# A change to a kernel

A Trainium2 kernel in Tile. Each change is traced through the code before it is run; then its result is given, and at the end why.

## The inputs

From the reference program:

~~~python
kernel_name = 'mk_xattn_ffn_d4_seqx_r8_67eef4'
~~~

The reference program's inputs, by name, type and shape:

~~~text
x: float32 [1, 1024, 128]
ctx_1024: float32 [1, 6404, 128]
mask_BxS2_bk0: bool [1, 6404]
L0_xattn_g1: float32 [128]
L0_xattn_b1: float32 [128]
L0_xattn_g2: float32 [128]
L0_xattn_b2: float32 [128]
L0_xattn_Wq: float32 [128, 1024]
L0_xattn_Wkv: float32 [128, 2048]
L0_xattn_Wout: float32 [1024, 128]
L0_ffn_gate_w: float32 [15, 128]
L0_ffn_fc1_w: float32 [15, 256, 128]
L0_ffn_fc1_b: float32 [15, 256]
L0_ffn_geglu_mult: float32 [15, 128]
L0_ffn_fc2_w: float32 [15, 128, 128]
L0_ffn_fc2_b: float32 [15, 128]
L0_ffn_s_fc1_w: float32 [512, 128]
L0_ffn_s_fc1_b: float32 [512]
L0_ffn_s_geglu_mult: float32 [256]
L0_ffn_s_fc2_w: float32 [128, 256]
L0_ffn_s_fc2_b: float32 [128]
L1_xattn_q_w: float32 [128, 128]
L1_xattn_q_b: float32 [128]
L1_xattn_k_w: float32 [128, 128]
L1_xattn_k_b: float32 [128]
L1_xattn_v_w: float32 [128, 128]
L1_xattn_v_b: float32 [128]
L1_xattn_out_w: float32 [128, 128]
L1_xattn_out_b: float32 [128]
L1_ffn_wr: float32 [128, 8]
L1_ffn_br: float32 [8]
L1_ffn_w1: float32 [8, 128, 512]
L1_ffn_b1: float32 [8, 512]
L1_ffn_w2: float32 [8, 512, 128]
L1_ffn_b2: float32 [8, 128]
L2_xattn_Wq: float32 [128, 128]
L2_xattn_Wk: float32 [128, 128]
L2_xattn_Wv: float32 [128, 128]
L2_xattn_Wo: float32 [128, 128]
L2_ffn_gate_w: float32 [512, 128]
L2_ffn_up_w: float32 [512, 128]
L2_ffn_down_w: float32 [128, 512]
L2_ffn_s_in: float32 [1]
L2_ffn_s_in_down: float32 [1]
L3_xattn_Wq: float32 [128, 128]
L3_xattn_bq: float32 [128]
L3_xattn_Wk: float32 [128, 128]
L3_xattn_bk: float32 [128]
L3_xattn_Wv: float32 [128, 128]
L3_xattn_bv: float32 [128]
L3_ffn_router_w: float32 [128, 8]
L3_ffn_w1: float32 [8, 128, 512]
L3_ffn_b1: float32 [8, 512]
L3_ffn_w2: float32 [8, 512, 128]
L3_ffn_b2: float32 [8, 128]
L3_ffn_gamma: float32 [8, 128]
L3_ffn_beta: float32 [8, 128]
~~~

## The kernel

This version passes the check below. Parts that the changes do not touch are left out, as marked.

~~~python
from contextlib import ExitStack
import numpy as np
import concourse.bass as bass
import concourse.tile as tile
from concourse import bass_isa, mybir
from concourse.bass import ds, ts
from concourse.masks import make_identity
F32 = mybir.dt.float32
F32R = mybir.dt.float32r
BF16 = mybir.dt.bfloat16
I32 = mybir.dt.int32
U8 = mybir.dt.uint8
# ... lines 13 to 15 left out
PSUM = bass.MemoryType.PSUM
P = 128
S = 1024
NT = S // P
HALF = 512
D = 128
NC = 6404
NH = 16
MASKED = -1.0e20
def chunks(n, size):
    return [(i, min(size, n - i)) for i in range(0, n, size)]
class Net:
    def __init__(self, ctx, tc, a, out):
        self.tc, self.nc, self.a, self.out = tc, tc.nc, a, out
        nc = self.nc
        self.const = ctx.enter_context(tc.tile_pool(name="const", bufs=1))
        self.small = ctx.enter_context(tc.tile_pool(name="small", bufs=3))
        self.xp = ctx.enter_context(tc.tile_pool(name="xp", bufs=1))
        self.ps_o = self.ps_s = self.ps_m = self.ps_pair = None
        self.ident = self.const.tile([P, P], F32, name="ident")
        make_identity(nc, self.ident)
        self.identb = self.const.tile([P, P], BF16, name="identb")
# ... lines 38 to 42 left out
        self.cols = self.const.tile([P, a["cols"].shape[1]], F32, name="cols")
# ... lines 44 to 46 left out
    def col(self, name, i=0, n=1):
        at = COLS[name][0] + i
        return self.cols[:, at : at + n]
    def o_tile(self):
        return self.ps_o.tile([P, 2, HALF], F32, tag="o", name="o_ps")
    def s_tile(self):
        return self.ps_s.tile([P, 2, HALF], F32, tag="s", name="s_ps")
    def m_tile(self):
        if self.ps_pair is not None:
            return self.pair_tile()[:, 0]
        return self.ps_m.tile([P, HALF], F32, tag="m", name="m_ps")
    def pair_tile(self):
        return self.ps_pair.tile([P, 2, HALF], F32, tag="pair", name="pair_ps")
    def common_banks(self, st):
        tc = self.tc
        self.ps_pair = None
        self.ps_o = st.enter_context(tc.tile_pool(name="ps_o", bufs=1, space=PSUM))
        self.ps_s = st.enter_context(tc.tile_pool(name="ps_s", bufs=2, space=PSUM))
        self.ps_m = st.enter_context(tc.tile_pool(name="ps_m", bufs=2, space=PSUM))
    def rstd(self, var, eps, n, rows=P):
# ... lines 67 to 72 left out
    def stats(self, src, n, rows=P):
        nc = self.nc
        st = self.small.tile([P, NT, 6], F32, tag="st", name="st")
# ... lines 76 to 80 left out
    def layernorm(self, dst, src, n, eps=1e-5, rows=P):
# ... lines 82 to 89 left out
    def transposed(self, src, n, rows=P):
# ... lines 91 to 96 left out
    def normed(self):
        nc = self.nc
        xn = self.xp.tile([P, NT, D], F32, tag="xn", name="xn")
        xnT = self.xp.tile([P, S], F32, tag="xnT", name="xnT")
        self.layernorm(xn, self.x, NT)
        for half in range(2):
# ... lines 103 to 107 left out
        for half in range(2):
# ... lines 109 to 117 left out
        for c0, n in chunks(NC // P * P, 4 * P):
# ... lines 119 to 129 left out
    def attn0(self):
        nc, tc, a = self.nc, self.tc, self.a
        ET = mybir.EngineType
        NK = NC + S
        DH = 64
        PAIRS = NH // 2
        HT = NT // 2
        blocks = chunks(NK, HALF)
        keys = chunks(NK, P)
        NB, NKT = len(blocks), len(keys)
        with ExitStack() as st:
            ps_o = st.enter_context(tc.tile_pool(name="a0ps_o", bufs=1, space=PSUM))
            ps_x = st.enter_context(tc.tile_pool(name="a0ps_x", bufs=2, space=PSUM))
            ps_b = st.enter_context(tc.tile_pool(name="a0ps_b", bufs=1, space=PSUM))
            self.ps_pair = None
            self.ps_m = st.enter_context(tc.tile_pool(name="a0ps_m", bufs=1, space=PSUM))
            def x_tile():
                return ps_x.tile([P, 2, HALF], F32, tag="x", name="x_ps")
            big = st.enter_context(tc.tile_pool(name="a0big", bufs=1))
            kvT = big.tile([P, NK], F32, name="kvT")
            kT = [big.tile([P, NK], F32, name=f"kT{i}") for i in range(2)]
            kTb = big.tile([P, NK], BF16, name="kTb")
# ... lines 152 to 155 left out
            mneg = big.tile([P, HT, P], F32, name="mneg")
# ... lines 157 to 161 left out
            with tc.tile_pool(name="a0raw", bufs=3) as rawp:
                lat = self.xp.tile([P, NT, D], F32, tag="xn", name="lat")
                self.layernorm(lat, self.x, NT)
                latn = self.xp.tile([P, NT, D], F32, tag="xnT", name="latn")
# ... lines 166 to 169 left out
                nc.scalar.activation(
                    kvT[:, NC:], m.rearrange("p h q -> p (h q)"), AF.Identity,
                    scale=self.col("g2"), bias=self.col("b2"),
# ... lines 173 to 209 left out
            pr = st.enter_context(tc.tile_pool(name="a0p", bufs=2))
# ... lines 211 to 213 left out
            ws, qs, qbs, mxs, rows_of, accs = {}, {}, {}, {}, {}, {}
# ... lines 215 to 241 left out
            def make_v(p, c0):
                some = keys[c0 : c0 + 4]
# ... lines 244 to 270 left out
            def max_to_rows(u):
                low = self.small.tile([P, HT, 2], F32, tag="low0", name="low0", bufs=2)
                high = self.small.tile([P, HT, 2], BF16, tag="high0", name="high0", bufs=2)
                nc.vector.tensor_reduce(low, mxs.pop(u), AX.X, ALU.max, negate=True)
                nc.vector.tensor_copy(high, low)
                parts = mneg.rearrange("p t (g r) -> p t g r", r=64)
# ... lines 277 to 304 left out
            def sums(u, c, pt):
                n = keys[c][1]
                if c < 2:
                    accs[u, c] = pr.tile([P, 2, HALF], F32, tag=f"acc{c}", name=f"acc{c}")
                on = 0 if c % 5 in (0, 2, 4) else 1
                eng = nc.gpsimd if on == 0 else nc.vector
                acc = accs[u, on]
# ... lines 312 to 315 left out
            def values(c, o, pt):
                n = keys[c][1]
                for g in range(2):
                    cols = slice(64 * g, 64 * g + 64)
                    nc.tensor.matmul(
                        o[cols], v[:n, c, cols], pt[:n, g], start=c == 0, stop=c == NKT - 1
                    )
            def finish(u, o):
                p, half = divmod(u, 2)
                ob = pr.tile([P, HALF], F32, tag="ob", name="ob", bufs=1)
# ... lines 326 to 328 left out
                for i in range(2):
                    for g in range(2):
                        cols = slice(64 * g, 64 * g + 64)
# ... lines 332 to 419 left out
    def ranks_below(self, pool, sc, n, k):
# ... lines 421 to 435 left out
        flat = "p t e f -> p (t e f)"
# ... lines 437 to 468 left out
        for half in range(2):
# ... lines 470 to 480 left out
    def ffn0(self):
        nc, tc, a = self.nc, self.tc, self.a
        E = 15
        with ExitStack() as st:
            self.common_banks(st)
            wp = st.enter_context(tc.tile_pool(name="f0w", bufs=1))
# ... lines 487 to 489 left out
            w2 = wp.tile([P, E, D], F32, name="w2")
# ... lines 491 to 504 left out
            xn, xnT = self.normed()
# ... lines 506 to 526 left out
            shared = [
# ... lines 528 to 555 left out
    def attn_softmax(self, ctxT, L, bo=None):
        nc, tc, a = self.nc, self.tc, self.a
        ET = mybir.EngineType
        blocks = chunks(NC, HALF)
        keys = chunks(NC, P)
        NB, NK = len(blocks), len(keys)
        NKP = NK * P
# ... lines 563 to 565 left out
        scale = 8.0**-0.5
        with ExitStack() as st:
            self.ps_pair = st.enter_context(tc.tile_pool(name=f"a{L}ps_m", bufs=2, space=PSUM))
            ps_x = st.enter_context(tc.tile_pool(name=f"a{L}ps_x", bufs=1, space=PSUM))
            ps_y = st.enter_context(tc.tile_pool(name=f"a{L}ps_y", bufs=1, space=PSUM))
            ps_o = st.enter_context(tc.tile_pool(name=f"a{L}ps_o", bufs=1, space=PSUM))
            dram = st.enter_context(
                tc.tile_pool(name=f"a{L}dram", bufs=1, space=bass.MemoryType.DRAM)
            )
            big = st.enter_context(tc.tile_pool(name=f"a{L}big", bufs=1))
            pr = st.enter_context(tc.tile_pool(name=f"a{L}p", bufs=2))
            kd = dram.tile([2, P, NC], F32, name="kd")
            qd = dram.tile([2, P, S], F32, name="qd")
            kS = [big.tile([P, NKP], F32R, name=f"kS{i}") for i in range(2)]
            qS = [big.tile([P, S], F32R, name=f"qS{i}") for i in range(2)]
            kb = big.tile([P, NC], BF16, name="kb")
            v = big.tile([P, NK, NH * VW + 24], F32, name="v")
            qbf = big.tile([P, S], BF16, name="qbf")
            mneg = big.tile([P, NT, P], F32, name="mneg")
            wq = big.tile([P, P], F32, name="wq")
            wk = big.tile([P, P], F32, name="wk")
            wv = big.tile([P, P], F32, name="wv")
# ... lines 588 to 614 left out
            xn, xnT = self.normed()
# ... lines 616 to 629 left out
            q32 = pr.tile([P, S], F32, tag="px", name="q32", bufs=3)
# ... lines 631 to 639 left out
            def load_parts(p):
                for g in range(2):
# ... lines 642 to 644 left out
                    for i in range(4):
# ... lines 646 to 649 left out
                        nc.sync.dma_start(
                            out=kS[p % 2][r : r + 8, :NC].bitcast(F32), in_=kd[i // 2, f]
                        )
            mxs, qzs = {}, {}
            def max_group(p, i):
                if i == 0:
                    mxs[p] = pr.tile([P, NT, NB, 2], F32, tag="mx", name="mx", bufs=2)
                    qzs[p] = pr.tile([P, S], BF16, tag="qz", name="qz")
                    nc.gpsimd.tensor_scalar_mul(qzs[p], qbf, self.col("pair", p))
                b, t = divmod(i, NT)
                at, n = blocks[b]
                m = self.pair_tile()
                for g in range(2):
                    r = slice(64 * g, 64 * g + 64)
                    nc.tensor.matmul(
                        m[:, g, :n], qzs[p][r, ts(t, P)], kb[r, at : at + n],
# ... lines 666 to 668 left out
            def max_found(p):
                nc.vector.tensor_reduce(
                    mneg.rearrange("p t (g r) -> p t g r", r=64)[:, :, :, 32],
                    mxs.pop(p).rearrange("p t b g -> p t g b"), AX.X, ALU.max, negate=True,
                )
            def max_to_rows(p):
                m = self.pair_tile()
                for t in range(NT):
                    nc.tensor.transpose(m[:, t // 4, ts(t % 4, P)], mneg[:, t], self.ident)
                q = qS[p % 2]
                nc.vector.tensor_tensor(
                    q, m.rearrange("p h q -> p (h q)"), q.bitcast(F32), ALU.add
                )
            for b0 in range(0, NB, 2):
                some = blocks[b0 : b0 + 2]
                at = some[0][0]
                n = sum(w for _, w in some)
                s = ps_x.tile([P, 2, HALF], F32, tag="x", name="x_ps")
                flat = s.rearrange("p h q -> p (h q)")
                for j, (c0, w) in enumerate(some):
                    nc.tensor.matmul(
                        s[:, j, :w], wk, ctxT[:, c0 : c0 + w], start=True, stop=True
                    )
                bk = self.col(f"L{L}_bk")
                nc.scalar.activation(kb[:, at : at + n], flat[:, :n], AF.Identity, bias=bk)
                k32 = pr.tile([P, 2 * HALF], F32, tag="px", name="k32", bufs=3)
                nc.scalar.activation(k32[:, :n], flat[:, :n], AF.Identity, bias=bk)
                kh = pr.tile([P, 2 * HALF], F32, tag="px", name="kh", bufs=3)
                nc.gpsimd.tensor_copy(kh[:, :n].bitcast(F32R), k32[:, :n])
                nc.gpsimd.tensor_tensor(k32[:, :n], k32[:, :n], kh[:, :n], ALU.subtract)
                nc.sync.dma_start(out=kd[0, :, at : at + n], in_=kh[:, :n])
                nc.sync.dma_start(out=kd[1, :, at : at + n], in_=k32[:, :n])
                for i in range(b0 * NT, (b0 + len(some)) * NT):
# ... lines 702 to 705 left out
            for c0 in range(0, NK, 8):
                some = keys[c0 : c0 + 8]
                s = ps_x.tile([P, 2, HALF], F32, tag="x", name="x_ps")
                sv = s.rearrange("p b (c d) -> p (b c) d", d=D)
                for j, (at, n) in enumerate(some):
                    nc.tensor.matmul(
                        sv[:n, j], ctxT[:, at : at + n], wv, start=True, stop=True
                    )
                full = sum(n == P for _, n in some)
                for j0, j1, n in ((0, full, P), (full, len(some), some[-1][1])):
                    if j0 < j1:
                        nc.scalar.copy(
                            v4[:n, c0 + j0 : c0 + j1, :, :8],
                            sv[:n, j0:j1].rearrange("p c (h d) -> p c h d", d=8),
                        )
            max_to_rows(0)
            per_pair = NB * NT
# ... lines 723 to 725 left out
            def more_max():
                p, i = divmod(made[0], per_pair)
# ... lines 728 to 731 left out
                if i == per_pair - 1:
                    max_found(p)
                    later.setdefault(step + 2, []).append(lambda: max_to_rows(p))
            def values(p, c, o, pts):
                n = keys[c][1]
                for j in range(4):
                    h = p + PAIRS * (j % 2)
                    nc.tensor.matmul(
                        o[32 * j : 32 * j + 32], v[:n, c, ds(VW * h, 32)], pts[j][:n],
                        start=c == 0, stop=c == NK - 1,
                    )
            def out_of_banks(o):
                ob = pr.tile([P, HALF], F32, tag="ob", name="ob")
                nc.scalar.copy(ob, o)
                dr = pr.tile([P, 16], F32, tag="dr", name="dr")
                dd = dram.tile([4, HALF], F32, tag="dd", name="dd", bufs=2)
                nc.sync.dma_start(
                    out=dd, in_=ob.rearrange("(j r) n -> j r n", r=32)[:, 8]
                )
                nc.sync.dma_start(out=dr, in_=dd.rearrange("j (a e) -> (j a) e", e=16))
                return ob, dr
            def inverted(dr):
                nc.vector.reciprocal(dr, dr)
                rr = pr.tile([4, HALF], F32, tag="rr", name="rr")
                rd = dram.tile([4, HALF], F32, tag="rd", name="rd", bufs=2)
                nc.sync.dma_start(out=rd.rearrange("j (a e) -> (j a) e", e=16), in_=dr)
                nc.sync.dma_start(out=rr, in_=rd)
                return rr
            def normalized(ob, rr):
                m = self.m_tile()
                nc.tensor.matmul(m, sel, rr, start=True, stop=True)
                nc.vector.tensor_tensor(ob, m, ob, ALU.mult)
            def projected(p, ob):
                y = self.pair_tile()
                for i in range(4):
                    for half in range(2):
                        r = slice(64 * half, 64 * half + 64)
                        nc.tensor.matmul(
                            y[:, half, ts(i, P)], ob[r, ts(i, P)], wo[r, p],
# ... lines 771 to 773 left out
                nc.vector.tensor_tensor(x, y.rearrange("p h q -> p (h q)"), x, ALU.add)
            def finish(p, o, at):
                got = {}
                def first():
                    got["ob"], got["dr"] = out_of_banks(o)
                def second():
                    got["rr"] = inverted(got["dr"])
                def third():
                    normalized(got["ob"], got["rr"])
                def fourth():
                    projected(p, got["ob"])
                first()
# ... lines 786 to 790 left out
            step = 0
            waiting = []
            accs = {}
            for _ in range(ahead):
                more_max()
            tiles = []
            for p in range(PAIRS):
                accs[p] = None
                pending = [(c, j) for c in range(NK) for j in range(4)]
                place = {}
                for c in range(NK):
                    for what in order[c % 3]:
                        if what == "M":
                            more_max()
                        elif what == "S":
                            two = (len(place) % 3) == 0
                            some = [pending.pop(0) for _ in range(2 if two else 1)]
                            n = keys[some[0][0]][1]
                            if two:
                                s = ps_x.tile([P, 2, HALF], F32, tag="x", name="x_ps")
                                pt = pr.tile([P, 2, HALF], F32, tag="px", name="px", bufs=3)
                            else:
                                s = ps_y.tile([P, 1, HALF], F32, tag="y", name="y_ps")
                                pt = pr.tile([P, 1, HALF], F32, tag="py", name="py", bufs=3)
                            for i, (c1, j) in enumerate(some):
                                half, g = divmod(j, 2)
                                r = slice(64 * g, 64 * g + KR)
                                nc.tensor.matmul(
                                    s[:, i], kS[p % 2][r, ts(c1, P)],
                                    qS[p % 2][r, ts(half, HALF)], start=True, stop=True,
                                )
                                place[c1, j] = pt[:, i]
                            nc.scalar.activation(pt[:n], s[:n], AF.Exp)
                        elif waiting:
                            pp, cc, pts = waiting.pop(0)
                            if accs[pp] is None:
                                accs[pp] = ps_o.tile([P, HALF], F32, tag="o", name="o_ps")
                            values(pp, cc, accs[pp], pts)
                            if cc == NK - 1:
                                finish(pp, accs[pp], step)
                    waiting.append((p, c, [place[c, j] for j in range(4)]))
                    if made[0] < per_pair + ahead + (step + 1) * per_pair / NK:
                        more_max()
                    for f in later.pop(step, ()):
                        f()
                    step += 1
            pp, cc, pts = waiting.pop(0)
            values(pp, cc, accs[pp], pts)
            finish(pp, accs[pp], step)
# ... lines 840 to 842 left out
        self.ps_pair = None
    def hidden(self, hp, xnT, w1, b1, e):
        nc = self.nc
        h = hp.tile([P, 4, S], F32, tag="h", name="h")
        for k in range(4):
            s = self.s_tile()
            for half in range(2):
                nc.tensor.matmul(
                    s[:, half], w1[:, ts(k, P)], xnT[:, ts(half, HALF)], start=True, stop=True
                )
            nc.scalar.activation(
                h[:, k], s.rearrange("p h q -> p (h q)"), AF.Gelu, bias=self.col(b1, 4 * e + k)
            )
        return h
    def expert_weights(self, wp, L, e):
        w1 = wp.tile([P, 512], F32, tag="w1", name="w1")
        w2 = wp.tile([P, 4, D], F32, tag="w2", name="w2")
        self.nc.sync.dma_start(out=w1, in_=self.a[f"L{L}_ffn_w1"][e])
        self.nc.scalar.dma_start(
            out=w2, in_=self.a[f"L{L}_ffn_w2"][e].rearrange("(k f) d -> f k d", f=P)
        )
        return w1, w2
    def ffn1(self):
        nc, tc, a = self.nc, self.tc, self.a
        E = 8
        with ExitStack() as st:
            self.common_banks(st)
            cp = st.enter_context(tc.tile_pool(name="f1c", bufs=1))
            wp = st.enter_context(tc.tile_pool(name="f1w", bufs=3))
            hp = st.enter_context(tc.tile_pool(name="f1h", bufs=2))
# ... lines 873 to 876 left out
            nc.sync.dma_start(out=br, in_=a["L1_ffn_br"].partition_broadcast(P))
            nc.sync.dma_start(out=b2, in_=a["L1_ffn_b2"])
            xn, xnT = self.normed()
            sc = cp.tile([P, NT, E], F32, name="sc")
            nc.vector.tensor_tensor(
                sc, self.router(xnT, wr, E), br.unsqueeze(1).to_broadcast([P, NT, E]), ALU.add
            )
            cw = self.ranks_below(cp, sc, E, 1)
            cT = self.weights_transposed(cp, cw, E)
            self.add_projected(cT, b2)
            for e in range(E):
                w1, w2 = self.expert_weights(wp, 1, e)
                h = self.hidden(hp, xnT, w1, "L1_b1", e)
                for half in range(2):
                    y = self.m_tile()
                    for i in range(4):
                        for k in range(4):
                            nc.tensor.matmul(
                                y[:, ts(i, P)], h[:, k, ts(4 * half + i, P)], w2[:, k],
                                start=k == 0, stop=k == 3,
                            )
# ... lines 898 to 915 stand in the diff
            for t, name in ((wq, "wq"), (wk, "wk"), (wv, "wv"), (wo, "wo")):
# ... lines 917 to 1033 stand in the diff
        nc.vector.tensor_reduce(m, w, AX.X, ALU.max, apply_absolute_value=True)
        gs = sp.tile([P, 1], F32, name=name + "s")
        nc.gpsimd.partition_all_reduce(gs, m, P, bass_isa.ReduceOp.max)
        nc.vector.reciprocal(gs, gs)
        nc.vector.tensor_scalar_mul(gs, gs, 448.0 * 6.0)
        return gs
    def inverse(self, sp, gs, name):
        r = sp.tile([P, 1], F32, name=name)
        self.nc.vector.reciprocal(r, gs)
        return r
    def quantize(self, qp, w, n, gs, igs):
        nc = self.nc
        nb = n // 16
        wb = w.rearrange("p (b s) -> p b s", s=16)
        def sm(tag):
            return qp.tile([P, 64], F32, tag=tag, name=tag)[:, :nb]
        sc, dq, tmp, c = sm("sc"), sm("dq"), sm("tmp"), sm("c")
        nc.vector.tensor_reduce(sc, wb, AX.X, ALU.max, apply_absolute_value=True)
        nc.vector.tensor_scalar(sc, sc, 1.0 / 6.0, gs, ALU.mult, ALU.mult)
        nc.vector.tensor_scalar(sc, sc, 448.0, 0.0, ALU.min, ALU.max)
        nc.vector.tensor_single_scalar(
            c.bitcast(I32), sc.bitcast(I32), 0x7F800000, ALU.bitwise_and
        )
        nc.vector.tensor_scalar(c, c, 2.0**-6, 1.5 * 2.0**20, ALU.max, ALU.mult)
        nc.vector.tensor_tensor(tmp, sc, c, ALU.add)
        nc.vector.tensor_tensor(tmp, tmp, c, ALU.subtract)
        nc.vector.tensor_scalar(dq, tmp, igs, None, ALU.mult)
        nc.vector.scalar_tensor_tensor(tmp, dq, 0.0, dq, ALU.is_equal, ALU.add)
        nc.vector.reciprocal(tmp, tmp)
        big = [qp.tile([P, S], F32, tag=f"q{i}", name=f"q{i}")[:, :n] for i in range(2)]
        mag, t = big
        nc.vector.tensor_tensor(
            mag.rearrange("p (b s) -> p b s", s=16), wb,
            tmp.unsqueeze(2).to_broadcast([P, nb, 16]), ALU.mult,
# ... lines 1068 to 1071 left out
        nc.vector.tensor_scalar(t, mag, 5.0, 2.0, ALU.is_ge, ALU.mult)
        nc.vector.scalar_tensor_tensor(t, mag, 3.5, t, ALU.is_ge, ALU.add)
        nc.vector.scalar_tensor_tensor(t, mag, 2.5, t, ALU.is_ge, ALU.add)
        nc.vector.tensor_scalar_mul(t, t, 2.0)
        for mid in (1.75, 1.25, 0.75, 0.25):
            nc.vector.scalar_tensor_tensor(t, mag, mid, t, ALU.is_ge, ALU.add)
        nc.vector.tensor_scalar_mul(dq, dq, 0.5)
        tb = t.rearrange("p (b s) -> p b s", s=16)
        nc.vector.tensor_tensor(tb, tb, dq.unsqueeze(2).to_broadcast([P, nb, 16]), ALU.mult)
# ... lines 1081 to 1084 left out
    def ffn2(self):
        nc, tc, a = self.nc, self.tc, self.a
        FF = 512
        with ExitStack() as st:
            self.common_banks(st)
            sp = st.enter_context(tc.tile_pool(name="f2s", bufs=1))
            qp = st.enter_context(tc.tile_pool(name="f2q", bufs=2))
            hp = st.enter_context(tc.tile_pool(name="f2h", bufs=2))
# ... lines 1093 to 1106 left out
            nc.vector.reciprocal(isin, sin)
            wT = {}
            for name, w in raw.items():
                flat = w.rearrange("p k d -> p (k d)")
                gs = self.global_scale(sp, flat, name + "m")
                self.quantize(qp, flat, FF, gs, self.inverse(sp, gs, name + "i"))
                wT[name] = sp.tile([P, FF], F32, name=name + "T")
# ... lines 1114 to 1116 left out
            self.quantize(qp, xn.rearrange("p t d -> p (t d)"), S, sin[:, 0:1], isin[:, 0:1])
            xqT = self.xp.tile([P, S], F32, tag="xnT", name="xqT")
            for half in range(2):
                m = self.transposed(xn[:, 4 * half : 4 * half + 4], 4)
                nc.vector.tensor_copy(xqT[:, ts(half, HALF)], m)
            for t2 in range(NT // 2):
                h = hp.tile([P, 2, FF], F32, tag="h", name="h")
                for i in range(2):
                    t = 2 * t2 + i
                    s = self.s_tile()
                    for k, name in enumerate(("gate", "up")):
                        nc.tensor.matmul(
                            s[:, k], xqT[:, ts(t, P)], wT[name], start=True, stop=True
# ... lines 1130 to 1132 left out
                    nc.vector.tensor_tensor(h[:, i], s[:, 1], g, ALU.mult)
                self.quantize(qp, h.rearrange("p i f -> p (i f)"), S, sin[:, 1:2], isin[:, 1:2])
                for i in range(2):
                    t = 2 * t2 + i
                    hT = hp.tile([P, FF], F32, tag="hT", name="hT")
                    nc.scalar.copy(
                        hT, self.transposed(h[:, i].rearrange("p (k d) -> p k d", d=P), 4)
                    )
                    y = self.m_tile()
                    for k in range(4):
                        nc.tensor.matmul(
                            y[:, :D], hT[:, ts(k, P)], wT["down"][:, ts(k, P)],
                            start=k == 0, stop=k == 3,
                        )
                    nc.vector.tensor_tensor(self.x[:, t], y[:, :D], self.x[:, t], ALU.add)
    def ffn3(self):
        nc, tc, a = self.nc, self.tc, self.a
        E = 8
        with ExitStack() as st:
            self.common_banks(st)
            cp = st.enter_context(tc.tile_pool(name="f3c", bufs=1))
            wp = st.enter_context(tc.tile_pool(name="f3w", bufs=3))
            hp = st.enter_context(tc.tile_pool(name="f3h", bufs=2))
# ... lines 1156 to 1163 left out
            xn, xnT = self.normed()
            lg = cp.tile([P, NT, E], F32, name="lg")
            nc.vector.tensor_copy(lg, self.router(xnT, wr, E))
            sel = self.ranks_below(cp, lg, E, 2)
            cw = self.exp_shifted(cp, lg, E, "cw")
            nc.vector.tensor_tensor(cw, cw, sel, ALU.mult)
# ... lines 1170 to 1172 left out
            for e in range(E):
                w1, w2 = self.expert_weights(wp, 3, e)
                h = self.hidden(hp, xnT, w1, "L3_b1", e)
                res = hp.tile([P, NT, D], F32, tag="res", name="res")
                for half in range(2):
                    y = self.m_tile()
                    for i in range(4):
                        yt = y[:, ts(i, P)]
                        for k in range(4):
                            nc.tensor.matmul(
                                yt, h[:, k, ts(4 * half + i, P)], w2[:, k], start=k == 0, stop=False
                            )
                        nc.tensor.matmul(yt, self.ones[:1, :], b2[:, e], start=False, stop=True)
                    tt = slice(4 * half, 4 * half + 4)
                    nc.vector.tensor_tensor(
                        res[:, tt], y.rearrange("p (t d) -> p t d", d=D), xn[:, tt], ALU.add
# ... lines 1189 to 1192 left out
                nc.vector.tensor_tensor(rg, r, cw[:, :, e], ALU.mult)
                for t in range(NT):
                    nc.vector.tensor_scalar(
                        res[:, t], res[:, t], mv[:, t, 0:1], rg[:, t : t + 1],
                        ALU.subtract, ALU.mult,
                    )
                nc.vector.tensor_tensor(
                    res, res, gam[:, e : e + 1].to_broadcast([P, NT, D]), ALU.mult
                )
                nc.vector.tensor_tensor(self.x, self.x, res, ALU.add)
    def run(self, stages):
# ... lines 1204 to 1208 left out
        with ExitStack() as st:
            cp = st.enter_context(tc.tile_pool(name="ctxp", bufs=1))
            if stages & {2, 4, 6}:
                ctxT = cp.tile([P, NC], F32, name="ctxT")
                with tc.tile_pool(name="ctxraw", bufs=3) as rawp, ExitStack() as banks:
                    self.common_banks(banks)
                    def keep(raw, c0, n, rows):
                        m = self.transposed(raw, n, rows)
                        nc.scalar.copy(ctxT[:, c0 : c0 + n * rows], m[:, : n * rows])
                    self.load_context(rawp, keep)
            if 2 in stages:
                self.attn_softmax(ctxT, 1, a["L1_bo"])
            if 3 in stages:
                self.ffn1()
            if 4 in stages:
                self.attn_heads(ctxT)
            if 5 in stages:
                self.ffn2()
            if 6 in stages:
                self.attn_softmax(ctxT, 3)
        if 7 in stages:
            self.ffn3()
        nc.sync.dma_start(out=self.out.rearrange("(t p) d -> p t d", p=P), in_=self.x)
COLS = {}
def _columns(inputs):
    i = inputs
    parts = {
        "g1": i["L0_xattn_g1"][:, None], "b1": i["L0_xattn_b1"][:, None],
        "g2": i["L0_xattn_g2"][:, None], "b2": i["L0_xattn_b2"][:, None],
        "L0_b1": i["L0_ffn_fc1_b"].reshape(30, P).T,
        "L0_mult": i["L0_ffn_geglu_mult"].T,
        "L0_sb1": i["L0_ffn_s_fc1_b"].reshape(4, P).T,
        "L0_smult": i["L0_ffn_s_geglu_mult"].reshape(2, P).T,
        "L1_bq": i["L1_xattn_q_b"][:, None], "L1_bk": i["L1_xattn_k_b"][:, None],
        "L1_bv": i["L1_xattn_v_b"][:, None],
        "L1_b1": i["L1_ffn_b1"].reshape(32, P).T,
        "L3_bq": i["L3_xattn_bq"][:, None], "L3_bk": i["L3_xattn_bk"][:, None],
# ... lines 1246 to 1263 stand in the diff
    for h in range(NH):
        g, p = divmod(h, NH // 2)
        for half in range(2):
            r = 64 * half + 32 * g
            out[r : r + 8, p] = w[8 * h : 8 * h + 8]
    return out
def arrays(inputs):
    i = {k: np.asarray(v) for k, v in inputs.items()}
    parts = lambda w: np.ascontiguousarray(w.transpose(0, 2, 1))
    den = np.repeat(np.eye(4, dtype=np.float32), 32, axis=1)
    out = {
        "x": i["x"][0], "ctx": i["ctx_1024"][0], "mask": i["mask_BxS2_bk0"],
        "cols": _columns(i), "den_rows": den,
        "L0_gateT": i["L0_ffn_gate_w"].T,
        "L0_w1T": i["L0_ffn_fc1_w"].transpose(2, 0, 1),
        "L0_w2T": i["L0_ffn_fc2_w"].transpose(2, 0, 1),
        "L0_s1T": i["L0_ffn_s_fc1_w"].T, "L0_s2T": i["L0_ffn_s_fc2_w"].T,
        "L0_b2": np.concatenate([i["L0_ffn_fc2_b"], i["L0_ffn_s_fc2_b"][None]]),
# ... lines 1282 to 1288 stand in the diff
        "L3_wo": _out_rows(np.eye(P, dtype=np.float32)),
    }
    for name in (
        "L0_xattn_Wq", "L0_xattn_Wkv", "L0_xattn_Wout", "L1_ffn_wr", "L1_ffn_br", "L1_ffn_w1",
        "L1_ffn_w2", "L1_ffn_b2", "L2_ffn_gate_w", "L2_ffn_up_w", "L2_ffn_down_w", "L2_ffn_s_in",
        "L2_ffn_s_in_down", "L3_ffn_router_w", "L3_ffn_w1", "L3_ffn_w2", "L3_ffn_b2",
        "L3_ffn_gamma", "L3_ffn_beta",
    ):
        out[name] = i[name]
    return {k: np.ascontiguousarray(v) for k, v in out.items()}
def program(nc, ins, stages=frozenset(range(8))):
    aps = {
        k: nc.dram_tensor(f"in_{k}", v.shape, mybir.dt.from_np(v.dtype), kind="ExternalInput").ap()
        for k, v in ins.items()
    }
    out = nc.dram_tensor("out_x", (S, D), F32, kind="ExternalOutput").ap()
    with tile.TileContext(nc) as tc, ExitStack() as ctx:
        Net(ctx, tc, aps, out).run(set(stages))
def kernel(**inputs):
    import concourse.bacc as bacc
    from concourse.bass_utils import run_bass_kernel_spmd
# ... lines 1310 to 1313 left out
    return r.results[0]["out_x"].reshape(1, S, D)
~~~

## The check

Each version is built for the chip and then run in the instruction-level simulator with its race detector on. The run must end, and the outputs must be finite and agree with the reference within bounds. A version can fail by a data race, a semaphore race, a deadlock, NaN or inf, wrong values, a read of memory that it has not written, or a refusal by the build. The simulator fills memory that was never written with NaN and refuses most reads of bytes that still belong to an earlier tile. Tile gives a tile its slot at its first write; tiles of one tag take their slots in the order in which the code first writes them, while other ready work may be reordered; a deadlock over slots is found when the kernel is built. The race detector takes semaphore waits and drains, with what follows from them, as order. Queue order serves between TensorE's matmuls and transposes, except in the row-tile case below; on another engine it does not order a compute instruction's write after an earlier compute instruction's read, whatever the distance. It also counts as data races, when nothing orders them, two engines on one PSUM bank and 32-partition quadrant, reads included; two matmuls from different row tiles of one tiling mode into one bank and quadrant; and two Pool instructions in which different Q7 cores both read or both write the same 16 partitions, the cores being counted from each operand's start partition. A wait on an engine's compute instruction covers its earlier compute instructions. Most reads of SBUF or PSUM bytes last written under another tensor's name are refused, padding included.

## Change 1, to the kernel above

~~~diff
--- before.py
+++ after.py
@@ -898,18 +898,30 @@
                     self.add_weighted(y, half, cw, e)
     def attn_heads(self, ctxT):
         nc, tc, a = self.nc, self.tc, self.a
+        ET = mybir.EngineType
         keys = chunks(NC, P)
+        blocks = chunks(NC, HALF)
+        NB, NK = len(blocks), len(keys)
+        K = NH // 2
         scale = 8.0**-0.5
         with ExitStack() as st:
-            self.common_banks(st)
+            self.ps_pair = st.enter_context(tc.tile_pool(name="a2ps_m", bufs=1, space=PSUM))
+            ps_x = st.enter_context(tc.tile_pool(name="a2ps_x", bufs=2, space=PSUM))
+            ps_o = st.enter_context(tc.tile_pool(name="a2ps_o", bufs=1, space=PSUM))
+            dram = st.enter_context(
+                tc.tile_pool(name="a2dram", bufs=1, space=bass.MemoryType.DRAM)
+            )
             big = st.enter_context(tc.tile_pool(name="a2big", bufs=1))
             pr = st.enter_context(tc.tile_pool(name="a2p", bufs=2))
-            kT = big.tile([P, NC], F32, name="kT")
-            kTb = big.tile([P, NC], BF16, name="kTb")
-            qz = big.tile([P, 4, S], F32, name="qz")
+            kd = dram.tile([2, P, NC], F32, name="kd2")
+            kst = dram.tile([4, P, NC], F32, name="kst")
+            qd = dram.tile([2, P, S], F32, name="qd2")
+            qst = dram.tile([4, P, S], F32, name="qst")
+            kb = big.tile([P, NC], BF16, name="kb2")
             qn = big.tile([P, 4, S], BF16, name="qn")
+            qS = big.tile([P, 4, S], F32R, name="qS2")
             vz = [big.tile([P, 4 * 136], F32, name=f"vz{i}") for i in range(2)]
-            wq = big.tile([P, 4, P], F32, name="wq")
+            wq = big.tile([P, D], F32, name="wq")
             wk = big.tile([P, D], F32, name="wk")
             wv = big.tile([P, D], F32, name="wv")
             wo = big.tile([P, D], F32, name="wo")
@@ -917,117 +929,198 @@
                 nc.sync.dma_start(out=t, in_=a[f"L2_{name}"])
             for t in vz:
                 nc.gpsimd.memset(t, 0.0)
+            st.enter_context(
+                tc.manual_schedule(engines={ET.PE, ET.Activation, ET.DVE, ET.Pool})
+            )
+            def e_tile(j):
+                return pr.tile([P, 4, HALF], F32, tag=f"e{j}", name=f"e{j}")
+            def flat(j, n):
+                return e_tile(j).rearrange("p h q -> p (h q)")[:, :n]
+            def stacked(dst, src, first, at, n):
+                for j in range(4):
+                    d = dst[j, :, at : at + n].rearrange("(g i d) n -> g i d n", g=4, i=4)
+                    for i in range(4):
+                        s = src[first(i), :, at : at + n].rearrange(
+                            "(g j d) n -> g j d n", g=4, j=4
+                        )
+                        nc.sync.dma_start(out=d[:, i], in_=s[:, j])
+            def parts(x32, to, at, n):
+                high = flat(2, n)
+                nc.gpsimd.tensor_copy(high.bitcast(F32R), x32)
+                nc.gpsimd.tensor_tensor(x32, x32, high, ALU.subtract)
+                nc.sync.dma_start(out=to[0, :, at : at + n], in_=high)
+                nc.sync.dma_start(out=to[1, :, at : at + n], in_=x32)
+            for b0 in range(0, NB, 4):
+                some = blocks[b0 : b0 + 4]
+                start = some[0][0]
+                n = sum(w for _, w in some)
+                k32 = flat(0, n)
+                for j0 in range(0, len(some), 2):
+                    two = some[j0 : j0 + 2]
+                    at = two[0][0]
+                    w2 = sum(w for _, w in two)
+                    s = ps_x.tile([P, 2, HALF], F32, tag="x", name="x_ps")
+                    both = s.rearrange("p h q -> p (h q)")
+                    for i, (c0, w) in enumerate(two):
+                        nc.tensor.matmul(
+                            s[:, i, :w], wk, ctxT[:, c0 : c0 + w], start=True, stop=True
+                        )
+                    nc.scalar.copy(kb[:, at : at + w2], both[:, :w2])
+                    nc.scalar.copy(k32[:, at - start : at - start + w2], both[:, :w2])
+                parts(k32, kd, start, n)
+                stacked(kst, kd, lambda i: i // 2, start, n)
             xn, xnT = self.normed()
+            s = ps_x.tile([P, 2, HALF], F32, tag="x", name="x_ps")
+            for half in range(2):
+                nc.tensor.matmul(s[:, half], wq, xnT[:, ts(half, HALF)], start=True, stop=True)
+            q32 = flat(1, S)
+            nc.scalar.activation(q32, s.rearrange("p h q -> p (h q)"), AF.Copy, scale=scale)
             for j in range(4):
-                for half in range(2):
-                    m = self.m_tile()
-                    nc.tensor.matmul(m, wq[:, j], xnT[:, ts(half, HALF)], start=True, stop=True)
-                    nc.vector.tensor_scalar_mul(qz[:, j, ts(half, HALF)], m, scale)
-                    nc.gpsimd.tensor_scalar_mul(
-                        qn[:, j, ts(half, HALF)], qz[:, j, ts(half, HALF)], -1.0
-                    )
-            for at, n in chunks(NC, HALF):
-                m = self.m_tile()
-                nc.tensor.matmul(m[:, :n], wk, ctxT[:, at : at + n], start=True, stop=True)
-                nc.vector.tensor_copy(kT[:, at : at + n], m[:, :n])
-                nc.gpsimd.tensor_copy(kTb[:, at : at + n], kT[:, at : at + n])
-            o = self.o_tile()
+                nc.gpsimd.tensor_scalar_mul(qn[:, j], q32, self.col("quad", j))
+            parts(q32, qd, 0, S)
+            stacked(qst, qd, lambda i: i % 2, 0, S)
+            nc.sync.dma_start(out=qS.bitcast(F32), in_=qst.rearrange("j p n -> p j n"))
             steps = [(c, at, n, half) for c, (at, n) in enumerate(keys) for half in range(2)]
-            def rows(i):
-                g = i % 4
-                return i // 4, g, slice(32 * g, 32 * g + 32)
-            def least_part(step, k, low):
-                c, at, n, half = step
-                s = self.s_tile()
-                for i in range(2):
-                    j, g, r = rows(2 * k + i)
-                    nc.tensor.matmul(
-                        s[:n, i], kTb[r, at : at + n], qn[r, j, ts(half, HALF)],
-                        start=True, stop=True,
-                    )
-                if k == 0:
-                    nc.vector.tensor_copy(low[:n], s[:n])
-                else:
-                    nc.vector.tensor_tensor(low[:n], s[:n], low[:n], ALU.min)
-            def exp_part(step, k, mneg, e):
-                c, at, n, half = step
-                s = self.s_tile()
-                for i in range(2):
-                    j, g, r = rows(2 * k + i)
-                    nc.tensor.matmul(
-                        s[:n, i], kT[r, at : at + n], qz[r, j, ts(half, HALF)],
-                        start=True, stop=False,
-                    )
-                for i in range(2):
-                    nc.tensor.matmul(
-                        s[:n, i], self.identb[:, :n], mneg, start=False, stop=True
-                    )
-                nc.scalar.activation(e[:n, 2 * k : 2 * k + 2], s[:n], AF.Exp)
-            def least(step, low):
-                n = step[2]
-                mneg = pr.tile([P, HALF], BF16, tag="mneg", name="mneg")
+            N = len(steps)
+            o = ps_o.tile([P, 2, HALF], F32, tag="o", name="o_ps")
+            lows, mnegs, es, accs, sums, invs, kts = {}, {}, {}, {}, {}, {}, {}
+            def load_keys(c):
+                at, n = keys[c]
+                kts[c] = pr.tile([P, 4, P], F32R, tag="kS", name="kS", bufs=3)
                 if n < P:
-                    nc.vector.memset(mneg, 0.0)
-                nc.vector.tensor_tensor(mneg[:n], low[:n, 0], low[:n, 1], ALU.min)
-                return mneg
-            def share(step, e):
-                n = step[2]
-                t = pr.tile([P, 8, HALF], F32, tag="t", name="t", bufs=1)
-                nc.vector.tensor_tensor(t[:n], e[:n, :8], e[:n, 8:], ALU.add)
-                nc.vector.tensor_tensor(t[:n, :4], t[:n, :4], t[:n, 4:], ALU.add)
-                nc.vector.tensor_tensor(t[:n, :2], t[:n, :2], t[:n, 2:4], ALU.add)
-                nc.vector.tensor_tensor(t[:n, 0], t[:n, 0], t[:n, 1], ALU.add)
-                nc.vector.reciprocal(t[:n, 1], t[:n, 0])
-                for k in range(4):
-                    es = e[:n, 4 * k : 4 * k + 4]
-                    nc.vector.tensor_tensor(
-                        es, es, t[:n, 1:2].to_broadcast([n, 4, HALF]), ALU.mult
-                    )
-            def make_values(c, at, n):
-                z = vz[c % 2]
-                m = self.m_tile()
-                nc.tensor.matmul(m[:n, :D], ctxT[:, at : at + n], wv, start=True, stop=True)
-                dst = z.rearrange("p (j x) -> p j x", x=136)[:n, :, :P]
+                    nc.gpsimd.memset(kts[c].bitcast(F32), 0.0)
+                nc.sync.dma_start(
+                    out=kts[c][:, :, :n].bitcast(F32),
+                    in_=kst[:, :, at : at + n].rearrange("j p n -> p j n"),
+                )
+            def make_values(c):
+                at, n = keys[c]
+                m = self.pair_tile()
+                nc.tensor.matmul(m[:n, 0, :D], ctxT[:, at : at + n], wv, start=True, stop=True)
+                dst = vz[c % 2].rearrange("p (j x) -> p j x", x=136)[:n, :, :P]
                 dst = dst.rearrange("p j (g y) -> p j g y", y=32)[:, :, :, :8]
-                src = m[:n, :D].rearrange("p (g j d) -> p j g d", g=4, j=4)
+                src = m[:n, 0, :D].rearrange("p (g j d) -> p j g d", g=4, j=4)
                 for j in range(4):
                     nc.vector.tensor_copy(dst[:, j], src[:, j])
-            def values(step, e):
-                c, at, n, half = step
-                if half == 0:
-                    make_values(c, at, n)
-                z = vz[c % 2]
-                for i in range(NH):
-                    j, g, r = rows(i)
+            def heads(k):
+                return [(k // 2, slice(32 * g, 32 * g + 32)) for g in (2 * (k % 2), 2 * (k % 2) + 1)]
+            def least_made(slot):
+                i, k = divmod(slot, K)
+                c, at, n, half = steps[i]
+                m = self.pair_tile()
+                for t, (j, r) in enumerate(heads(k)):
                     nc.tensor.matmul(
-                        o[r, half], z[:n, ds(P * j + 32 * g, 32)], e[:n, i],
-                        start=c == 0 and j == 0, stop=c == len(keys) - 1 and j == 3,
-                    )
-            def new_low():
-                return pr.tile([P, 2, HALF], F32, tag="low", name="low")
-            low = new_low()
-            for k in range(8):
-                least_part(steps[0], k, low)
-            mneg = least(steps[0], low)
-            done = None
-            for i, step in enumerate(steps):
-                after = steps[i + 1] if i + 1 < len(steps) else None
-                e = pr.tile([P, NH, HALF], F32, tag="e", name="e")
-                low = new_low() if after else None
-                for k in range(8):
-                    exp_part(step, k, mneg, e)
-                    if after:
-                        least_part(after, k, low)
-                if after:
-                    mneg = least(after, low)
-                share(step, e)
-                if done:
-                    values(*done)
-                done = (step, e)
-            values(*done)
-            ob = pr.tile([P, 2, HALF], F32, tag="ob", name="ob", bufs=1)
+                        m[:n, t], kb[r, at : at + n], qn[r, j, ts(half, HALF)],
+                        start=True, stop=True,
+                    )
+                if k == 0:
+                    lows[i] = pr.tile([P, 2, HALF], BF16, tag="low", name="low")
+                    t = lows[i]
+                else:
+                    t = pr.tile([P, 2, HALF], BF16, tag="lb", name="lb", bufs=3)
+                nc.scalar.copy(t[:n], m[:n])
+                return t
+            def least_so_far(slot, t):
+                i, k = divmod(slot, K)
+                n = steps[i][2]
+                low = lows[i]
+                if k:
+                    nc.vector.tensor_tensor(low[:n], t[:n], low[:n], ALU.min)
+                if k == K - 1:
+                    mnegs[i] = pr.tile([P, HALF], BF16, tag="mneg", name="mneg")
+                    nc.vector.tensor_tensor(mnegs[i][:n], low[:n, 0], low[:n, 1], ALU.min)
+            def pair(i, k):
+                at = 2 * (k % 2)
+                return es[i, k // 2][: steps[i][2], at : at + 2]
+            def exps(slot):
+                i, k = divmod(slot, K)
+                c, at, n, half = steps[i]
+                if k % 2 == 0:
+                    es[i, k // 2] = e_tile(k // 2)
+                s = ps_x.tile([P, 2, HALF], F32, tag="x", name="x_ps")
+                for t, (j, r) in enumerate(heads(k)):
+                    nc.tensor.matmul(
+                        s[:, t], kts[c][r, j], qS[r, j, ts(half, HALF)], start=True, stop=False
+                    )
+                for t in range(2):
+                    nc.tensor.matmul(
+                        s[:, t], self.identb[:n], mnegs[i][:n], start=False, stop=True
+                    )
+                nc.scalar.activation(pair(i, k), s[:n], AF.Exp)
+            def summed(slot):
+                i, k = divmod(slot, K)
+                n = steps[i][2]
+                if k == 0:
+                    return
+                if k == 1:
+                    accs[i] = pr.tile([P, 2, HALF], F32, tag="acc", name="acc")
+                before = pair(i, 0) if k == 1 else accs[i][:n]
+                nc.vector.tensor_tensor(accs[i][:n], before, pair(i, k), ALU.add)
+                if k == K - 1:
+                    sums[i] = pr.tile([P, HALF], F32, tag="sum", name="sum")
+                    nc.vector.tensor_tensor(
+                        sums[i][:n], accs[i][:n, 0], accs[i][:n, 1], ALU.add
+                    )
+            def inverted(i):
+                n = steps[i][2]
+                t = sums[i]
+                nc.scalar.activation(t[:n], t[:n], AF.Ln)
+                invs[i] = pr.tile([P, HALF], F32, tag="inv", name="inv")
+                nc.scalar.activation(invs[i][:n], t[:n], AF.Exp, scale=-1.0)
+            def shared(i, k, eng):
+                n = steps[i][2]
+                e = pair(i, k)
+                r = invs[i][:n].unsqueeze(1).to_broadcast([n, 2, HALF])
+                eng.tensor_tensor(e, e, r, ALU.mult)
+            def values(i, j, part):
+                c, at, n, half = steps[i]
+                for g in range(4):
+                    cols = ts(part, HALF // 2)
+                    nc.tensor.matmul(
+                        o[32 * g : 32 * g + 32, half, cols], vz[c % 2][:n, ds(P * j + 32 * g, 32)],
+                        es[i, j][:n, g, cols],
+                        start=c == 0 and j == 0 and part == 0,
+                        stop=c == NK - 1 and j == 3 and part == 1,
+                    )
+            AHEAD = K + 2
+            VALUES = K + 6
+            SLOTS = N * K
+            kept = {}
+            for c in range(2):
+                load_keys(c)
+            for slot in range(AHEAD):
+                least_so_far(slot, least_made(slot))
+            for slot in range(SLOTS + 3 * K):
+                i, k = divmod(slot, K)
+                if k == 0 and slot < SLOTS:
+                    c, half = steps[i][0], steps[i][3]
+                    if half == 0 and c + 2 < NK:
+                        load_keys(c + 2)
+                if slot + AHEAD < SLOTS:
+                    kept[slot + AHEAD] = least_made(slot + AHEAD)
+                if slot < SLOTS:
+                    exps(slot)
+                at = slot - VALUES
+                if 0 <= at < SLOTS:
+                    if at % (2 * K) == 0:
+                        make_values(steps[at // K][0])
+                    values(at // K, at % K // 2, at % 2)
+                if 0 < slot <= SLOTS:
+                    summed(slot - 1)
+                if slot - 1 + AHEAD in kept:
+                    least_so_far(slot - 1 + AHEAD, kept.pop(slot - 1 + AHEAD))
+                if 1 <= i <= N:
+                    if k == 1:
+                        inverted(i - 1)
+                    elif k == 2:
+                        for p in range(K - 1):
+                            shared(i - 1, p, nc.gpsimd)
+                    elif k == 3:
+                        shared(i - 1, K - 1, nc.vector)
+            ob = e_tile(0)[:, :2]
             nc.vector.tensor_copy(ob, o)
             self.add_projected(ob.rearrange("p h q -> p (h q)"), wo)
+        self.ps_pair = None
     def global_scale(self, sp, w, name):
         nc = self.nc
         m = sp.tile([P, 1], F32, name=name)
@@ -1246,18 +1339,13 @@
         "L3_bv": i["L3_xattn_bv"][:, None],
         "L3_b1": i["L3_ffn_b1"].reshape(32, P).T,
         "pair": np.tile(np.repeat(np.eye(8, dtype=np.float32), 8, axis=0), (2, 1)),
+        "quad": -np.tile(np.repeat(np.eye(4, dtype=np.float32), 8, axis=0), (4, 1)),
     }
     at = 0
     for name, p in parts.items():
         COLS[name] = (at, p.shape[1])
         at += p.shape[1]
     return np.concatenate(list(parts.values()), 1)
-def _by_group(w):
-    w = np.asarray(w)
-    out = np.zeros((w.shape[1], P, 4), w.dtype)
-    for h in range(NH):
-        out[:, 8 * h : 8 * h + 8, h % 4] = w[8 * h : 8 * h + 8].T
-    return out
 def _out_rows(w):
     w = np.asarray(w)
     out = np.zeros((P, NH // 2, w.shape[1]), w.dtype)
@@ -1282,7 +1370,7 @@
         "L1_wq": i["L1_xattn_q_w"].T, "L1_wk": i["L1_xattn_k_w"].T,
         "L1_wv": i["L1_xattn_v_w"].T, "L1_won": i["L1_xattn_out_w"].T,
         "L1_wo": _out_rows(i["L1_xattn_out_w"].T), "L1_bo": i["L1_xattn_out_b"],
-        "L2_wq": parts(_by_group(i["L2_xattn_Wq"])), "L2_wk": i["L2_xattn_Wk"].T,
+        "L2_wq": i["L2_xattn_Wq"].T, "L2_wk": i["L2_xattn_Wk"].T,
         "L2_wv": i["L2_xattn_Wv"].T, "L2_wo": i["L2_xattn_Wo"].T,
         "L3_wq": i["L3_xattn_Wq"].T, "L3_wk": i["L3_xattn_Wk"].T,
         "L3_wv": i["L3_xattn_Wv"].T, "L3_won": np.eye(P, dtype=np.float32),
~~~

### Trace

1. The hunks, in order.
- Hunk 1: `common_banks` goes. New PSUM pools are `a2ps_m` (bufs=1, tag "pair"), `a2ps_x` (bufs=2, tag "x") and `a2ps_o` (bufs=1). DRAM tiles `kd`, `kst`, `qd`, `qst` are new. `kT`, `kTb`, `qz` give way to `kb`, `qS`; `wq` becomes [P, D].
- Hunk 2: `manual_schedule` on PE, ACT, DVE and Pool; K and Q split into high and low parts and stacked through DRAM; tags e0..e3, kS, low, lb, mneg, acc, sum, inv; a slot loop over `least_made`, `exps`, `values`, `summed`, `inverted`, `shared`.
- Hunk 3: column group "quad" is added and `_by_group` is removed.
- Hunk 4: `L2_wq` is the plain transpose.

2. PSUM space. Pair 2 banks, x 2×2, o 2: 8 of 8 banks. `m_tile` draws from `ps_pair` while it is set, so `normed` and `add_projected` need no further bank.

3. SBUF space, bytes per partition. `a2big`: kb 12808, qn 8192, qS 16384, vz 4352, weights 2048, total 43784. `a2p`: e0..e3 4×2×8192 = 65536, kS 6144, low 4096, lb 6144, mneg 2048, acc 8192, sum 4096, inv 4096, total 100352. The old pools held kT, kTb, qz, e (65536), t and low and came to about 171000 bytes. The new sum of 144136 is smaller.

4. Stacking. `blocks` has 13 entries, the last of width 260; groups start at b0 = 0, 4, 8, 12 and `k32` is at most 2048 wide, the size of an e tile. For b0 = 12, `both[:, :260]` reads what `s[:, 0, :260]` wrote. Row (g, i, d) of `kst[j]` is head 4g+j, part i//2: high, high, low, low. For `qst` the parts are i%2: high, low, high, low. A 32-row contraction gives (kh+kl)·(qh+ql), the full product. "quad" column j is −1 on rows where (row//8)%4 = j, so `qn[r, j]` against `kb[r]` gives minus the score of head 4g+j. The DRAM tiles are pool tiles, so Tile orders the store and the restack.

5. Head mapping. `heads(k)` gives j = k//2 and g = 2(k%2)+t. `pair(i, k)` writes index 2(k%2)+t of `es[i, j]`, which is g. `values` reads `es[i, j][:n, g]` with `ds(P * j + 32 * g, 32)`; in `vz` block j starts at 136j, so head (g, j) lands at offset 8j of the 32 columns. The indices agree.

6. Row tiles in `least_made`. The two matmuls use rows 32g and 32g+32 and write `m[:n, 0]` and `m[:n, 1]`, separate banks. The next `m` reuses the one slot only after `nc.scalar.copy(t[:n], m[:n])` has read both banks, a wait from PE on ACT. Only ACT reads `m` now.

7. Row tiles in `exps`. Bank t gets a 32-row matmul, then `self.identb[:n]` with `mnegs[i][:n]`, 128 rows for full chunks: a different tiling mode. For the last chunk, 6404 − 50×128 = 4, so n = 4 and both `identb[:4]` and `mnegs[i][:4]` start at partition 0 with 4 rows. The removed code used `self.identb[:, :n]` with a full `mneg` and a memset, always 128 rows. Is the new matmul a row tile at row 0 in the same mode as the score matmul? The score matmul has 32 rows and 128 output columns (`kts[c][r, j]`, `s[:, t]`). The shift matmul has 4 rows, which fit one 32-row strip, and 128 output columns, also `s[:, t]`. Both are 32-row, 128-column tiles.

8. Following step 7 at c = 50, i = 100, slot 800, k = 0. Bank 0 gets rows 0..31, bank 1 gets rows 32..63. Then the shift matmul writes bank 0 from row tile 0, the same tile. It then writes bank 1 from row tile 0, over all four quadrants that row tile 32 has just written. What orders those two? Both are on the PE queue with no wait between them: `mnegs[100]` was written at slot 790 and is long ready, and ACT reads `s` only afterwards. The Trainium skill, "PSUM — Partial Sum Buffer", states that different row tiles cannot access one bank at the same time, that software must synchronise them, and that the chip raises a collision or gives wrong sums. The check counts exactly this pair as a data race. For odd k the rows are 64 and 96, so both banks conflict.

9. Accumulation bits in `values`. `start` is set at c = 0, j = 0, part 0 for each g and each half, that is once per bank and quadrant. It clears the bits over the bank's quadrant; part 1 at j = 0 finds columns 256..511 clear and overwrites; j = 1 adds on both. The Trainium skill, "PSUM — Partial Sum Buffer", gives this as a working idiom for disjoint columns. All these matmuls start at row 0, n = 4 included, so one row tile writes `o`.

10. Timing of the loop, step i at slots 8i..8i+7. `least_so_far(slot - 1 + AHEAD)` finishes `mnegs[i]` at slot 8i−2, so the "790" of step 8 is 798; it still precedes slot 800, and the wait on it sits before the first shift matmul on DVE's tick, which does not cover PE's own score matmul. `mnegs[0]` comes from the prologue. `summed(8i+7)` runs at 8i+8, `inverted` at 8i+9, `shared` at 8i+10 and 8i+11, `values` at 8i+14..8i+21. Each read follows its write.

11. Slot rings under the fixed order. Tag e_j has two slots. `es[i+2, j]` is first written at slot 8i+16+2j by ACT; `es[i, j]` is last read by `values` at slots 8i+14+2j and 8i+15+2j. The release comes earlier in program order, so no cycle. `lb` holds two live tiles of three. `kS` for c+2 loads at slot 16c, after chunk c−1 ended at 16c−1. `vz[c % 2]` is rewritten at 16c+46, after the last read at 16c+29. `make_values` takes the pair slot after the ACT copy of the same slot and DVE frees it.

12. Operands. Pool touches only SBUF in `parts` and `shared`, all from partition 0. The DMAs into `qS` and `kts` use `.bitcast(F32)`, so no cast falls on the sync queue. The memset for n < P fills the columns that the 128-column score matmul reads. `s[:n]`, `low[:n]` and `sums[i][:n]` read only written rows. Low parts reach the float32r matmul unrounded; the error is small against the high part. `Ln` and `Exp` share a table set, and the sum over 16 heads is near 1 or above, so `Ln` is finite. The body of `add_projected` is left out.

13. Weighing. Space, indices, accumulation bits and slot rings close. The pair in step 8 stands on every schedule, since nothing on the page puts a wait between the row-32 matmul and the 4-row matmul into bank 1. It is met late, at slot 800, but before any output is compared. A build refusal over the float32r operands is possible but has no printed support. The forecast is a PSUM bank conflict between row tiles in `exps` on the last key chunk.

Verdict before the run: it fails with a data race (chance of passing: 20 in 100).

### Result

The version failed with a data race.

~~~text
PsumBankConflict: PSUM bank conflict (core 0): PE WRITE(x_ps_43729) and the earlier PE WRITE(x_ps_43729) both use PSUM bank 3, partitions 0-31, and nothing orders them: the earlier instruction is PE instruction #30957 and engine PE is only synchronized with PE instructions through #30941. PSUM collision: two Tensor Engine matmuls from different row tiles (stationary operands at SBUF partitions 32 and 0, tiling mode 32x128) write the same PSUM bank quadrant (partitions 0-127 and 0-127) without ordering. The PE array runs different row tiles of one tiling mode concurrently; on trn2 this is NRT error 1004 (PSUM_COLLISION) at 4 or more fp32 columns per matmul and silently wrong sums at 1-2 columns.
Prior Instruction I-43731 :  PE Matmult out=[dt.float32@x_ps_43729_set+512:[[1024, 128], [1, 512]]] in=[dt.float32r@qS2_27718_set+131072:[[4096, 32], [1, 512]], dt.float32r@kS_43092_set+16384:[[512, 32], [1, 128]]] start_tensor_calc=True stop_tensor_calc=False tile_size=(32, 128) tile_position=(32, 0) 
Current Instruction I-43733 :  PE Matmult out=[dt.float32@x_ps_43729_set+512:[[1024, 128], [1, 512]]] in=[dt.bfloat16@mneg_43705_set:[[512, 4], [1, 512]], dt.bfloat16@identb_69_set:[[128, 4], [1, 128]]] start_tensor_calc=False stop_tensor_calc=True tile_size=(32, 128) tile_position=(0, 0) ldweights=False  update:S[PE_49]+=4
~~~

## Trying a fix

Step 8 found this fault: instructions I-43731 (stationary rows at 32) and I-43733 (`identb`, 4 rows at 0) write offset 512 of `x_ps_43729`, both in mode 32x128. A repair must give the shift matmul all 128 rows, with zeros in `mneg` beyond row n.

~~~diff
--- before.py
+++ after.py
@@ -1029,4 +1029,6 @@
                 if k == K - 1:
                     mnegs[i] = pr.tile([P, HALF], BF16, tag="mneg", name="mneg")
+                    if n < P:
+                        nc.vector.memset(mnegs[i], 0.0)
                     nc.vector.tensor_tensor(mnegs[i][:n], low[:n, 0], low[:n, 1], ALU.min)
             def pair(i, k):
@@ -1045,5 +1047,5 @@
                 for t in range(2):
                     nc.tensor.matmul(
-                        s[:, t], self.identb[:n], mnegs[i][:n], start=False, stop=True
+                        s[:, t], self.identb, mnegs[i], start=False, stop=True
                     )
                 nc.scalar.activation(pair(i, k), s[:n], AF.Exp)
~~~

The shift matmul now has 128 rows on every chunk, the form that all full chunks already ran before the failure. Zeroed rows 4 to 127 of `mneg` add nothing to the four rows read. The memset uses the same tile and engine, so space and slot order stay. What remains is the tail that the run never reached: the last chunk's values, `add_projected` from `a2ps_m`, and the final tolerance on the values. Chance of passing: 85 in 100.

The patched version passed the check.

The pass confirms that the last key chunk, `add_projected` and the output comparison hold; the patched version was not run on a chip. The patch cures the fault: the 32-row shift tile at row 0 no longer exists. It gives up the short contraction on that chunk and adds one memset for each of its two steps. Both hunks were run together, so neither is proven alone. The try's "A repair must give the shift matmul all 128 rows" was too strict: the fault needs two row tiles of one mode with nothing ordering them, so a wait between the two matmuls would also have removed it. Its list of what remained was short: the failed run had not reached the stages after `attn_heads` either.

## Why change 1 failed

The rule stands in the message and in the Trainium skill, "PSUM — Partial Sum Buffer": different row tiles of one tiling mode must not write one bank and quadrant unsynchronised. Before the change, `self.identb[:, :n], mneg` kept the shift matmul at 128 rows, with a memset of `mneg` for `n < P`. The pair is a fault on a chip too: the skill page reports error 1004 at 4 or more fp32 columns, and these matmuls write 512.

The trace in hindsight. Steps 7 and 8 decided it, and the message confirms the tile size that step 7 inferred.

Step 8 is false in "`mnegs[100]` was written at slot 790 and is long ready": its last write is `least_so_far(807)`, and slot − 1 + 10 = 807 gives slot 798, as step 10 corrected.

The build refusal over float32r operands left open in step 13 did not occur. Step 12's "the error is small" was a guess when written; the patched version keeps the same split, and its outputs agree with the reference within bounds. Step 12 left `add_projected` open because its body is not printed; the patched version ran through it. Step 3's "about 171000" for the old pools is slightly high: the printed lines give 70936 bytes for `a2big` and 96256 for `a2p`, 167192 in all. The new sum is still smaller.

To carry over. When a change slices a matmul's contraction rows by a tail size such as `[:n]`, work out the tile size for the last chunk: with fewer rows it can become a row tile, as 4 rows became a 32-row tile here. Then check whether a matmul from another row tile of the same mode writes the same PSUM bank and quadrant with only queue order between them.
